# A change to a kernel

A Trainium2 kernel in raw Bass. Each change is traced through the code before it is run; then its result is given, and at the end why.

## The inputs

From the reference program:

~~~python
kernel_name = 'mk_decoder_preln_d1_seqx_r4_39f440'
~~~

The reference program's inputs, by name, type and shape:

~~~text
x: float32 [16, 128, 256]
ctx_1024: float32 [16, 128, 256]
L0_attn_W_qkv: float32 [256, 768]
L0_attn_W_proj: float32 [256, 256]
L0_attn_b_proj: float32 [256]
L0_attn_lambda_q1: float32 [8]
L0_attn_lambda_k1: float32 [8]
L0_attn_lambda_q2: float32 [8]
L0_attn_lambda_k2: float32 [8]
L0_attn_subln_w: float32 [16]
L0_xattn_Wq: float32 [256, 256]
L0_xattn_bq: float32 [256]
L0_xattn_Wk: float32 [256, 256]
L0_xattn_bk: float32 [256]
L0_xattn_Wv: float32 [256, 256]
L0_xattn_bv: float32 [256]
L0_xattn_Wf: float32 [256, 256]
L0_xattn_bf: float32 [256]
L0_ffn_router_w: float32 [256, 16]
L0_ffn_expert_bias: float32 [16]
L0_ffn_shared_w1: float32 [1, 256, 1024]
L0_ffn_shared_w2: float32 [1, 256, 1024]
L0_ffn_shared_w3: float32 [1, 1024, 256]
L0_ffn_routed_w1: float32 [16, 256, 256]
L0_ffn_routed_w2: float32 [16, 256, 256]
L0_ffn_routed_w3: float32 [16, 256, 256]
~~~

## The kernel

This version passes the check below. Parts that the changes do not touch are left out, as marked.

~~~python
from contextlib import ExitStack
import numpy as np
import concourse.bass as bass
from concourse import mybir
ALU = mybir.AluOpType
ACT = mybir.ActivationFunctionType
F32 = mybir.dt.float32
BF16 = mybir.dt.bfloat16
I32 = mybir.dt.int32
U32 = mybir.dt.uint32
AX_X = mybir.AxisListType.X
ds = bass.ds
P = 128
NB, D = 16, 256
T = NB * P
KT = D // P
H, HD = 16, 8
NMAP = 2 * H
VD = 2 * HD
VP = 32
LAMBDA_INIT = 0.8 - 0.6 * float(np.exp(-0.3 * 12))
EPS = 1e-5
FLT_MAX = float(np.finfo(np.float32).max)
SQ_MAX = (FLT_MAX / VD) ** 0.5 * (1 - 2.0 ** -20)
SUM_MAX = FLT_MAX / VD ** 2
TEMPERATURE = 8.0
NE, RH, SH = 16, 256, 1024
NT = 2 * T // P + NE
CB = 4
NC = NB // CB
CT = CB * P
PAIRS = [(0, 0), (0, 1), (1, 0), (1, 1), (0, 2), (2, 0)]
KQ = len(PAIRS) * HD
KM = KQ + 3
START = 4096
class Line:
    def __init__(self, eng, sem, step=1, hold=None):
        self.eng, self.sem, self.step, self.hold = eng, sem, step, hold
        self.base, self.k = 0, 0
    def mark(self, ins):
        ins.then_inc(self.sem, self.step)
        self.k += self.step
        return (self, self.base, self.k)
    def last(self):
        return (self, self.base, self.k)
    def wait(self, *tokens):
        for line, base, k in tokens:
            self.eng.wait_ge(line.sem, base + k)
            if self.hold is not None and not isinstance(base, int):
                self.eng.sem_inc(self.hold, 1)
    def settle(self):
        self.wait(self.last())
class Count:
    def __init__(self, eng, sem, step=1):
        self.sem, self.step = sem, step
        eng.sem_inc(sem, START)
    def up(self, ins):
        ins.then_inc(self.sem, self.step)
    def at(self, n):
        return (self, n * self.step, START + self.step)
class Loop:
    def __init__(self, nc, n, lines, name):
        self.nc, self.n, self.lines, self.name, self.per = nc, n, lines, name, PER[name]
    def __enter__(self):
        self.cm = self.nc.Fori(0, self.n)
        self.i = self.cm.__enter__()
        self.outer = [(l.base, l.k) for l in self.lines]
        for l, per in zip(self.lines, self.per):
            l.base, l.k = self.i * per + (l.base + l.k), 0
        return self.i
    def __exit__(self, *exc):
        if exc[0] is None:
            got = [l.k for l in self.lines]
            assert got == self.per, f"{self.name} marks per iteration: {got}"
        r = self.cm.__exit__(*exc)
        for l, per, (base, k) in zip(self.lines, self.per, self.outer):
            l.base, l.k = base, k + per * self.n
        return r
def decoder_layer(nc, x, ctx_1024, W_qkv, W_proj, b_proj, lq1, lk1, lq2, lk2, subln_w,
# ... lines 80 to 82 left out
    with es:
        def sb(name, shape, dt=F32, stack=es):
            return stack.enter_context(nc.sbuf_tensor(name, shape, dt))
        ps = es.enter_context(nc.psum_tensor("ps", [P, 8, 512], F32))
        def sem(name):
            return es.enter_context(nc.semaphore(name))
        V = Line(nc.vector, sem("done_vector"), hold=sem("hold_vector"))
        A = Line(nc.scalar, sem("done_scalar"))
        M = Line(nc.tensor, sem("done_tensor"))
        G = Line(nc.gpsimd, sem("done_gpsimd"), hold=sem("hold_gpsimd"))
        hold_sync = sem("hold_sync")
        Lw = Line(nc.sync, sem("loads_once"), 16, hold_sync)
        Lc = Line(nc.sync, sem("loads_of_chunk"), 16, hold_sync)
        Lm = Line(nc.sync, sem("loads_of_maxima"), 16, hold_sync)
# ... lines 97 to 100 left out
        lines = [V, A, M, G, Lw, Lc, Lm]
        turned, raised, flipped, lowered = (Count(nc.tensor, sem(n)) for n in ("turned", "raised", "flipped", "lowered"))
# ... lines 103 to 106 left out
        compute = [V, A, M, G]
        def join():
            marks = [l.last() for l in lines]
            for e in compute:
                e.wait(*marks)
            Lw.wait(*marks[:4])
        X = sb("X", [P, NB, D])
        ident = sb("ident", [P, P])
        identb = sb("identb", [P, P], BF16)
# ... lines 116 to 119 left out
        xT = sb("xT", [P, KT, CT])
# ... lines 121 to 131 left out
        neg_lam = sb("neg_lam", [P, 1])
# ... lines 133 to 135 left out
        WT = {n: sb("WT" + n, [P, KT, D], F32, p2) for n in ("q", "k", "v", "f")}
        Ob = sb("Ob", [P, NB, 4, 4, VD], F32, p2)
        def load(dst, src):
            return Lw.mark(nc.sync.dma_start(dst, src))
        def row(v, n):
            return v.rearrange("(o n) -> o n", o=1).to_broadcast([P, n])
# ... lines 142 to 156 left out
        def layernorm_T(c):
# ... lines 158 to 167 left out
            for j in range(CB):
# ... lines 169 to 171 left out
                if j >= 2:
                    M.wait(copied[j - 2])
                for k in range(KT):
                    r = nc.tensor.transpose(ps[:, j % 2, k * P:(k + 1) * P], xn[:, j, k * P:(k + 1) * P], ident[:, :])
                turned = M.mark(r)
                A.wait(turned)
                copied.append(A.mark(nc.scalar.activation(
                    xT[:, :, j * P:(j + 1) * P], ps[:, j % 2, 0:D].rearrange("p (k t) -> p k t", k=KT), ACT.Copy)))
# ... lines 180 to 189 left out
        for dst, src, n in ((bp_b, b_proj, D), (bv_b, bv, D), (bf_b, bf, D)):
# ... lines 191 to 197 left out
        zeroed = V.mark(nc.vector.memset(sub_c[:, :], 0.0))
        Lw.wait(V.last())
        for j in range(4):
            load(Wp[32 * j:32 * j + VD, :, :], W_proj.rearrange("(a j d) n -> j d a n", j=4, d=VD)[j])
# ... lines 202 to 204 left out
        G.mark(nc.gpsimd.affine_select(out=ident[:, :], in_=ident[:, :], compare_op=ALU.not_equal, fill=1.0,
                                       base=0, pattern=[[-1, P]], channel_multiplier=1))
        V.wait(G.last())
        V.mark(nc.vector.tensor_copy(identb[:, :], ident[:, :]))
        p1 = ExitStack()
        Wqkv = sb("Wqkv", [P, KT, 3 * D], F32, p1)
        Vt = sb("Vt", [P, NB, H, VD], F32, p1)
        p0 = ExitStack()
# ... lines 213 to 227 left out
        for i in range(2):
            V.mark(nc.vector.tensor_reduce(lw[:, i:i + 1], lam[:, 2 * i, :], AX_X, ALU.add))
        A.wait(V.last())
        A.mark(nc.scalar.activation(lw[:, 2:4], lw[:, 0:2], ACT.Exp))
        V.wait(A.last())
        V.mark(nc.vector.tensor_tensor(lw[:, 4:5], lw[:, 3:4], lw[:, 2:3], ALU.subtract))
        V.settle()
# ... lines 235 to 239 left out
        with ExitStack() as s1:
            part = sb("part", [P, 3, 4, CT], BF16, s1)
            rest = sb("rest", [P, 2, CT], F32, s1)
            with Loop(nc, NC, lines, "qkv") as c:
# ... lines 244 to 247 left out
                for f in range(4):
                    bank = 2 + f
                    for k in range(KT):
                        r = nc.tensor.matmul(ps[:, bank, :], Wqkv[:, k, f * P:(f + 1) * P], xT[:, k, :],
# ... lines 252 to 274 left out
                for q in range(3):
                    Lc.wait((first[3], second, third[3])[q])
                    Lc.mark(nc.sync.dma_start(qk_parts[q, :, :, ds(c * CT, CT)].rearrange("f p t -> p f t"),
                                              part[:, q, :, :]))
            join()
        with ExitStack() as s2:
            packs = [[sb(f"pack_{n}{u}", [64, NMAP, 2 * P], BF16, s2) for u in range(2)] for n in "qk"]
            Qp, Kp = packs
            Vs = sb("Vs", [P, 2, H, VP], F32, s2)
            nmax = sb("nmax", [P, 2, NMAP], F32, s2)
            mrest = sb("mrest", [P, 2, NMAP], F32, s2)
            mpart = sb("mpart", [P, 2, 3 * NMAP], BF16, s2)
            mT = sb("mT", [3 * NMAP, 2, P], BF16, s2)
            prob = sb("prob", [P, 4, 512], F32, s2)
            OT = sb("OT", [P, 2, 1024], F32, s2)
            rden = sb("rden", [P, 2, 4, 2, 4], F32, s2)
            o2 = sb("o2", [P, 4, 4, VD], F32, s2)
            o1 = sb("o1", [P, 4, 4, VD], F32, s2)
            for u in range(2):
                V.mark(nc.vector.memset(Kp[u][32:64, :, :], 1.0))
# ... lines 295 to 297 left out
            with Loop(nc, NC, lines, "attn") as c:
                join()
                landed = []
                for u in range(2):
                    for dst, f0, which in ((Qp, 0, 0), (Kp, 2, 1)):
                        for r, pr in enumerate(PAIRS):
                            src = qk_parts[pr[which], f0:f0 + 2, :, ds(c * CT + u * 2 * P, 2 * P)]
                            for f in range(2):
                                Lc.mark(nc.sync.dma_start(dst[u][r * HD:(r + 1) * HD, f * H:(f + 1) * H, :],
                                                          src[f].rearrange("(h d) t -> d h t", d=HD)))
                    landed.append(Lc.last())
                landed = [landed[1]] * 2
                maxed, mput, exped, pv_done, otr, vsd, comb = {}, {}, {}, {}, {}, {}, {}
                def scores(u, g):
                    lo = (u % 2) * P
                    M.wait(landed[u // 2])
                    n = u * 8 + g
                    if n >= 2:
                        M.wait(maxed[n - 2])
                    for m in range(4):
                        j = 4 * g + m
                        r = nc.tensor.matmul(ps[:, g % 2, m * P:(m + 1) * P], Qp[u // 2][0:KQ, j, lo:lo + P],
                                             Kp[u // 2][0:KQ, j, lo:lo + P], start=True, stop=True)
                    V.wait(M.mark(r))
                    maxed[n] = V.mark(nc.vector.tensor_reduce(
                        nmax[:, u % 2, 4 * g:4 * g + 4], ps[:, g % 2, :].rearrange("p (m t) -> p m t", m=4),
                        AX_X, ALU.max, negate=True))
                def put_max(u):
                    b, lo = u % 2, (u % 2) * P
                    if u >= 2:
                        V.wait(mput[u - 2][0])
                    V.settle()
                    V.mark(nc.vector.tensor_copy(mpart[:, b, 0:NMAP], nmax[:, b, :]))
                    V.settle()
                    V.mark(nc.vector.tensor_tensor(mrest[:, b, :], nmax[:, b, :], mpart[:, b, 0:NMAP], ALU.subtract))
                    V.settle()
                    V.mark(nc.vector.tensor_copy(mpart[:, b, NMAP:2 * NMAP], mrest[:, b, :]))
                    V.settle()
                    V.mark(nc.vector.tensor_tensor(mpart[:, b, 2 * NMAP:], mrest[:, b, :], mpart[:, b, NMAP:2 * NMAP],
                                                   ALU.subtract))
                    M.wait(V.last())
                    if u >= 1:
                        M.wait(mput[u - 1][1])
                    turned = M.mark(nc.tensor.transpose(ps[0:3 * NMAP, 7, 0:P // 2].bitcast(BF16), mpart[:, b, :],
                                                        identb[:, :]))
                    A.wait(turned)
                    if u >= 2:
                        A.wait(mput[u - 2][2])
                    copied = A.mark(nc.scalar.activation(mT[:, b, :], ps[0:3 * NMAP, 7, 0:P // 2].bitcast(BF16), ACT.Copy))
                    Lm.wait(copied)
                    for q in range(3):
                        put = Lm.mark(nc.sync.dma_start(Qp[u // 2][KQ + q:KQ + q + 1, :, lo:lo + P],
                                                        mT[q * NMAP:(q + 1) * NMAP, b, :]))
                    mput[u] = (turned, copied, put)
                def exps(u, g):
                    lo, n = (u % 2) * P, u * 8 + g
                    bank = 2 + n % 3
                    M.wait(mput[u][2])
                    if n >= 3:
                        M.wait(exped[n - 3])
                    for hh in range(2):
                        for m in range(2):
                            j = m * H + 2 * g + hh
                            r = nc.tensor.matmul(ps[:, bank, (2 * hh + m) * P:(2 * hh + m + 1) * P],
                                                 Kp[u // 2][0:KM, j, lo:lo + P], Qp[u // 2][0:KM, j, lo:lo + P],
                                                 start=True, stop=True)
                    A.wait(M.mark(r))
                    if n >= 4:
                        A.wait(pv_done[n - 4])
                    exped[n] = A.mark(nc.scalar.activation(prob[:, n % 4, :], ps[:, bank, :], ACT.Exp, scale=HD ** -0.5))
                def values(u):
                    if u >= 2:
                        G.wait(pv_done[(u - 2) * 8 + 7])
                    vsd[u] = G.mark(nc.gpsimd.tensor_copy(
                        Vs[:, u % 2, :, 0:VD], Vt[:, ds(c * CB + u, 1), :, :].rearrange("p o h d -> p (o h) d")))
                def pv(u, g):
                    n, bank = u * 8 + g, 5 + g // 4
                    M.wait(exped[n], vsd[u])
                    if u >= 1 and g % 4 == 0:
                        M.wait(otr[(u - 1, g // 4)])
                    for hh in range(2):
                        h = 2 * g + hh
                        q, col = 32 * (h % 4), (h // 4 % 2) * 2 * P
                        r = nc.tensor.matmul(ps[q:q + VP, bank, col:col + 2 * P], Vs[:, u % 2, h, :],
                                             prob[:, n % 4, hh * 2 * P:(hh + 1) * 2 * P], start=True, stop=True,
                                             tile_position=(0, q))
                    pv_done[n] = M.mark(r)
                def turn(u, half):
                    V.wait(pv_done[u * 8 + half * 4 + 3])
                    if u >= 2:
                        V.wait(comb[u - 2])
                    otr[(u, half)] = V.mark(nc.vector.transpose(OT[:, u % 2, half * 512:(half + 1) * 512],
                                                                ps[:, 5 + half, :]))
                def combine(u):
                    o = OT[:, u % 2, :].rearrange("p (a m k d) -> p a m k d", a=4, m=2, k=4)
                    if u >= 2:
                        V.wait(comb[u - 2])
                    V.settle()
                    rd = rden[:, u % 2, :, :, :]
                    for m in range(2):
                        V.mark(nc.vector.reciprocal(rd[:, :, m, :], o[:, :, m, :, VD]))
                    V.settle()
                    V.mark(nc.vector.tensor_scalar(rd[:, :, 1, :], rd[:, :, 1, :], neg_lam[:, 0:1], None, ALU.mult))
                    G.wait(V.last())
                    def by(m):
                        return rd[:, :, m, :].unsqueeze(3).to_broadcast([P, 4, 4, VD])
                    G.mark(nc.gpsimd.tensor_tensor(o1[:, :, :, :], o[:, :, 0, :, 0:VD], by(0), ALU.mult))
                    G.mark(nc.gpsimd.tensor_tensor(o2[:, :, :, :], o[:, :, 1, :, 0:VD], by(1), ALU.mult))
                    G.settle()
                    comb[u] = G.mark(nc.gpsimd.tensor_tensor(
                        Ob[:, ds(c * CB + u, 1), :, :, :].rearrange("p o a k d -> p (o a k d)"),
                        o1[:, :, :, :].rearrange("p a k d -> p (a k d)"),
                        o2[:, :, :, :].rearrange("p a k d -> p (a k d)"), ALU.add))
                    G.settle()
                LEAD = 4
                values(0)
                for g in range(8):
                    scores(0, g)
                put_max(0)
                for u in range(CB):
                    if u + 1 < CB:
                        values(u + 1)
                        for g in range(LEAD):
                            scores(u + 1, g)
                    for g in range(8):
                        exps(u, g)
                        if u + 1 < CB and g + LEAD < 8:
                            scores(u + 1, g + LEAD)
                        if g == 8 - LEAD and u + 1 < CB:
                            put_max(u + 1)
                        if g >= 1:
                            pv(u, g - 1)
                        if g == 4 + 1:
                            turn(u, 0)
                    pv(u, 7)
                    turn(u, 1)
                    combine(u)
            join()
        p1.close()
        if upto == 2:
            fin = Lw.mark(nc.sync.dma_start(dbg, Ob[:, :, :, :, :].rearrange("p b a k d -> p (b a k d)")))
            nc.sync.wait_ge(Lw.sem, Lw.k)
            return
        wts = ExitStack()
        def wt(name, shape):
            return wts.enter_context(nc.sbuf_tensor(name, shape, F32, side="right"))
# ... lines 444 to 449 left out
        with ExitStack() as s3:
# ... lines 451 to 467 left out
            with Loop(nc, NC, lines, "cross") as c:
# ... lines 469 to 473 left out
                V.mark(nc.vector.tensor_scalar(sq[:, :, :], sq[:, :, :], -SQ_MAX, None, ALU.max))
                A.wait(V.last())
                A.mark(nc.scalar.activation(sq[:, :, :], sq[:, :, :], ACT.Square))
                V.wait(A.last())
                V.mark(nc.vector.tensor_reduce(va[:, :], sq[:, :, :], AX_X, ALU.add))
                V.settle()
# ... lines 480 to 490 left out
                o_turned = V.mark(nc.vector.transpose(oT[:, :, :, :].rearrange("p b a t -> p (b a t)"),
                                                    ONp[:, :, :, :].rearrange("p b a d -> p (b a d)")))
                M.wait(o_turned)
                for j in range(CB):
                    for a in range(4):
# ... lines 496 to 504 left out
                V.settle()
                M.wait(Lc.last())
                G.wait(Lc.last())
                cc = []
                for j in range(CB):
# ... lines 510 to 518 left out
                xr = layernorm_T(c)
                M.wait(cc[-1], xr[-1], V.last())
                for i, (dst, w, b, src) in enumerate(((kT, "k", bk_c, cT), (qT, "q", bq_c, xT))):
                    for e in range(KT):
# ... lines 523 to 545 left out
                V.mark(nc.vector.tensor_scalar(nm[:, :], nm[:, :], 1.0 / TEMPERATURE, None, ALU.mult))
                A.wait(V.last())
                for j in range(CB):
                    A.mark(nc.scalar.activation(pr_[:, j, :], ps[:, j, 0:P], ACT.Exp, scale=1.0 / TEMPERATURE,
                                                bias=nm[:, j:j + 1], accum_out=den[:, j:j + 1]))
                V.wait(A.last())
                V.mark(nc.vector.reciprocal(den[:, :], den[:, :]))
                V.settle()
                for j in range(CB):
                    V.mark(nc.vector.tensor_scalar(pr_[:, j, :], pr_[:, j, :], den[:, j:j + 1], None, ALU.mult))
                    M.wait(V.last())
                    A.wait(M.mark(nc.tensor.transpose(ps[:, 4, j * P:(j + 1) * P], pr_[:, j, :], ident[:, :])))
                tp = A.mark(nc.scalar.activation(pT[:, :, :].rearrange("p b t -> p (b t)"), ps[:, 4, :], ACT.Copy))
                M.wait(tp)
                for j in range(CB):
# ... lines 561 to 571 left out
                    V.mark(nc.vector.tensor_tensor(fo[:, j, :], ps[:, 4 + j, 0:D], bf_b[:, :], ALU.add))
                A.wait(V.last())
                A.mark(nc.scalar.activation(fo[:, :, :], fo[:, :, :], ACT.Gelu))
                G.wait(A.last())
                G.mark(nc.gpsimd.tensor_tensor(fo[:, :, :], fo[:, :, :], Cx[:, :, :], ALU.add))
                G.settle()
# ... lines 578 to 580 left out
        if upto == 3:
            fin = Lw.mark(nc.sync.dma_start(dbg, X[:, :, :].rearrange("p b d -> p (b d)")))
            nc.sync.wait_ge(Lw.sem, Lw.k)
            return
        p2.close()
        with ExitStack() as s4:
            Wr = sb("Wr", [P, KT, NE], F32, s4)
            eb = sb("eb", [P, NE], F32, s4)
            XN = sb("XN", [P, NB, D], F32, s4)
# ... lines 590 to 616 left out
            with ExitStack() as sr:
# ... lines 618 to 623 left out
                before = sb("before", [P, NB + 1, NE], F32, sr)
# ... lines 625 to 647 left out
                def vec(ins):
                    V.mark(ins)
                    V.settle()
                def wide(v):
                    return v[:, :].unsqueeze(1).to_broadcast([P, NB, NE])
                def per_token(v):
                    return v.unsqueeze(2).to_broadcast([P, NB, NE])
                def flat(v):
                    return v[:, :, :].rearrange("p j e -> p (j e)")
# ... lines 657 to 685 left out
                for i, chosen in enumerate((first, second)):
                    vec(nc.vector.tensor_tensor(eq[:, :, :], slot[:, :, :], chosen[:, :, :], ALU.mult))
                    vec(nc.vector.tensor_reduce(top[:, :], eq[:, :, :], AX_X, ALU.add))
                    vec(nc.vector.tensor_copy(slot_i[:, i, :], top[:, :]))
                G.wait(V.last())
                G.wait(Lz.last())
                for i in range(2):
                    for b in range(NB):
# ... lines 694 to 706 left out
            for e in compute:
                e.wait(Lx.last())
            def shared(c):
                join()
                Lc.mark(nc.sync.dma_start(xT[:, :, :], xT_all[ds(c, 1), :, :, :].rearrange("o p k t -> p (o k) t")))
                M.wait(Lc.last())
                had = {}
                for f in range(SH // P):
# ... lines 715 to 744 left out
            def turn_x(n, p):
                Lc.wait(turned.at(n - 2))
                fetched[p].up(nc.sync.dma_start(xg[:, p, :], x_slots[ds(n * P, P), :]))
                M.wait(fetched[p].at((n - p) // 2), xcopied.at(n - 2))
                for k in range(KT):
                    r = nc.tensor.transpose(ps[:, p, k * P:(k + 1) * P], xg[:, p, k * P:(k + 1) * P], ident[:, :])
                turned.up(r)
                A.wait(turned.at(n), raised.at(n - 2))
                xcopied.up(nc.scalar.activation(xt[:, p, :, :].rearrange("p k t -> p (k t)"), ps[:, p, 0:D], ACT.Copy))
            def raise_(n, p):
                e = nc.tensor.value_load(expert_of[0:1, ds(n, 1)], min_val=0, max_val=NE - 1)
                M.wait(xcopied.at(n), gated.at(n - 2))
                for k in range(KT):
                    r = nc.tensor.matmul(ps[:, 2 + p, :], xt[:, p, k, :],
                                         W12[:, ds(e, 1), k, :].rearrange("p o f -> p (o f)"),
                                         start=(k == 0), stop=(k == KT - 1))
                raised.up(r)
                A.wait(raised.at(n), flipped.at(n - 2))
                acted.up(nc.scalar.activation(sa[:, p, :], ps[:, 2 + p, 0:RH], ACT.Silu))
                V.wait(acted.at(n))
                gated.up(nc.vector.tensor_tensor(sa[:, p, :], sa[:, p, :], ps[:, 2 + p, RH:2 * RH], ALU.mult))
            def flip(n, p):
                M.wait(gated.at(n), hcopied.at(n - 2))
                for k in range(KT):
                    r = nc.tensor.transpose(ps[:, 4 + p, k * P:(k + 1) * P], sa[:, p, k * P:(k + 1) * P], ident[:, :])
                flipped.up(r)
                A.wait(flipped.at(n), lowered.at(n - 2))
                hcopied.up(nc.scalar.activation(ht[:, p, :, :].rearrange("p k t -> p (k t)"), ps[:, 4 + p, 0:D], ACT.Copy))
            def lower(n, p):
                e = nc.tensor.value_load(expert_of[0:1, ds(n, 1)], min_val=0, max_val=NE - 1)
                M.wait(hcopied.at(n), yput.at(n - 2))
                for k in range(KT):
                    r = nc.tensor.matmul(ps[:, 6 + p, 0:D], ht[:, p, k, :],
                                         W3[:, ds(e, 1), k, :].rearrange("p o f -> p (o f)"),
                                         start=(k == 0), stop=(k == KT - 1))
                lowered.up(r)
                V.wait(lowered.at(n), stored[p].at((n - p) // 2 - 1))
                yput.up(nc.vector.tensor_copy(yo[:, p, :], ps[:, 6 + p, 0:D]))
                A.wait(yput.at(n))
                stored[p].up(nc.scalar.dma_start(y_slots[ds(n * P, P), :], yo[:, p, :]))
            turn_x(0, 0)
# ... lines 786 to 802 left out
            yg = sb("yg", [P, 4, D], F32, s4)
            G.wait(stored[0].at(NT // 2 - 1), stored[1].at(NT // 2 - 1))
            with Loop(nc, NC // 2, lines, "shared") as c:
                shared(c + NC // 2)
            join()
            added = {}
            for b in range(NB):
# ... lines 810 to 821 left out
                if b % CB == CB - 1:
                    Lc.wait(V.last())
                    Lc.mark(nc.sync.dma_start(out.rearrange("b p d -> p b d")[:, b + 1 - CB:b + 1, :],
                                              X[:, b + 1 - CB:b + 1, :]))
            nc.sync.wait_ge(Lc.sem, Lc.base + Lc.k)
            join()
        wts.close()
PER = {
    "qkv": [32, 12, 12, 4, 0, 48, 0],
    "attn": [68, 36, 100, 16, 0, 768, 192],
# ... lines 832 to 835 left out
_INS = ['x', 'ctx_1024', 'L0_attn_W_qkv', 'L0_attn_W_proj', 'L0_attn_b_proj', 'L0_attn_lambda_q1',
# ... lines 837 to 840 left out
def scratch(nc):
    return [nc.dram_tensor("qk_parts", (3, 4, P, T), BF16, kind="Internal").ap(),
            nc.dram_tensor("xT_all", (NC, P, KT, CT), F32, kind="Internal").ap(),
            nc.dram_tensor("x_slots", (NT * P, D), F32, kind="Internal").ap(),
            nc.dram_tensor("y_slots", (NT * P, D), F32, kind="Internal").ap()]
def kernel(**inputs):
# ... lines 847 to 850 left out
    for name in _INS:
        a = np.ascontiguousarray(inputs[name])
        arrays[f"in_{name}_dram"] = a
        args.append(nc.dram_tensor(f"in_{name}_dram", a.shape, F32, kind="ExternalInput").ap())
    args.append(nc.dram_tensor("out_0_dram", (NB, P, D), F32, kind="ExternalOutput").ap())
# ... lines 856 to 860 left out
~~~

## The check

Each version is built for the chip and then run in the instruction-level simulator with its race detector on. The run must end, and the outputs must be finite and agree with the reference within bounds. A version can fail by a data race, a semaphore race, a deadlock, NaN or inf, wrong values, a read of memory that it has not written, or a refusal by the build. The simulator fills memory that was never written with NaN and refuses most reads of bytes that still belong to an earlier tile.

## Change 1, to the kernel above

~~~diff
--- before.py
+++ after.py
@@ -29,7 +29,13 @@
 CB = 4
 NC = NB // CB
 CT = CB * P
-PAIRS = [(0, 0), (0, 1), (1, 0), (1, 1), (0, 2), (2, 0)]
+PAIRS = [(0, 0), (0, 1), (0, 2), (1, 0), (1, 1), (2, 0)]
+Q_RUNS = [(r, pr[0], 1) for r, pr in enumerate(PAIRS)]
+K_RUNS = [(0, 0, 3), (3, 0, 2), (5, 0, 1)]
+FETCHES = len(Q_RUNS) + len(K_RUNS) + 1
+HU = H // 2
+MU = 2 * HU
+UNITS, LEAD = 4, 3
 KQ = len(PAIRS) * HD
 KM = KQ + 3
 START = 4096
@@ -51,11 +57,11 @@
     def settle(self):
         self.wait(self.last())
 class Count:
-    def __init__(self, eng, sem, step=1):
-        self.sem, self.step = sem, step
+    def __init__(self, eng, sem, step=1, inc=None):
+        self.sem, self.step, self.inc = sem, step, inc or step
         eng.sem_inc(sem, START)
     def up(self, ins):
-        ins.then_inc(self.sem, self.step)
+        ins.then_inc(self.sem, self.inc)
     def at(self, n):
         return (self, n * self.step, START + self.step)
 class Loop:
@@ -237,6 +243,23 @@
                                        ALU.mult, ALU.mult))
         join()
         p0.close()
+        Wqk = sb("Wqk", [P, KT, 4, HD, MU], F32, p1)
+        for f in range(4):
+            for k in range(KT):
+                for m in range(2):
+                    c0 = f // 2 * D + m * P + f % 2 * HU * HD
+                    V.mark(nc.vector.tensor_copy(Wqk[:, k, f, :, m * HU:(m + 1) * HU],
+                                                 Wqkv[:, k, c0:c0 + HU * HD].rearrange("p (h d) -> p d h", d=HD)))
+        s2 = ExitStack()
+        Qp, Kp = ([sb(f"pack_{n}{u}", [P, MU, 2 * P], BF16, s2) for u in range(UNITS)] for n in "qk")
+        nothing = sb("nothing", [3, MU * 2 * P], BF16, s2)
+        G.mark(nc.gpsimd.memset(nothing[:, :], 0.0))
+        for u in range(UNITS):
+            G.mark(nc.gpsimd.memset(Qp[u][32:, :, :], 0.0))
+            G.mark(nc.gpsimd.memset(Kp[u][32:, :, :], 0.0))
+        G.settle()
+        for u in range(UNITS):
+            G.mark(nc.gpsimd.memset(Kp[u][32:KM, :, :], 1.0))
         with ExitStack() as s1:
             part = sb("part", [P, 3, 4, CT], BF16, s1)
             rest = sb("rest", [P, 2, CT], F32, s1)
@@ -248,7 +271,7 @@
                 for f in range(4):
                     bank = 2 + f
                     for k in range(KT):
-                        r = nc.tensor.matmul(ps[:, bank, :], Wqkv[:, k, f * P:(f + 1) * P], xT[:, k, :],
+                        r = nc.tensor.matmul(ps[:, bank, :], Wqk[:, k, f, :, :].rearrange("p d m -> p (d m)"), xT[:, k, :],
                                              start=(k == 0), stop=(k == KT - 1))
                     made = M.mark(r)
                     A.wait(made)
@@ -274,165 +297,172 @@
                         Vt[:, ds(c * CB + j, 1), :, :].rearrange("p o h d -> p (o h d)"), ps[:, 6 + j % 2, 0:D], ACT.Copy)))
                 for q in range(3):
                     Lc.wait((first[3], second, third[3])[q])
-                    Lc.mark(nc.sync.dma_start(qk_parts[q, :, :, ds(c * CT, CT)].rearrange("f p t -> p f t"),
-                                              part[:, q, :, :]))
+                    for n in range(2):
+                        Lc.mark(nc.sync.dma_start(
+                            qk_parts[ds(c * 2 + n, 1), :, q, :, :, :].rearrange("o f d m t -> (o d m) f t"),
+                            part[:, q, :, n * 2 * P:(n + 1) * 2 * P]))
             join()
-        with ExitStack() as s2:
-            packs = [[sb(f"pack_{n}{u}", [64, NMAP, 2 * P], BF16, s2) for u in range(2)] for n in "qk"]
-            Qp, Kp = packs
-            Vs = sb("Vs", [P, 2, H, VP], F32, s2)
-            nmax = sb("nmax", [P, 2, NMAP], F32, s2)
-            mrest = sb("mrest", [P, 2, NMAP], F32, s2)
-            mpart = sb("mpart", [P, 2, 3 * NMAP], BF16, s2)
-            mT = sb("mT", [3 * NMAP, 2, P], BF16, s2)
-            prob = sb("prob", [P, 4, 512], F32, s2)
-            OT = sb("OT", [P, 2, 1024], F32, s2)
-            rden = sb("rden", [P, 2, 4, 2, 4], F32, s2)
-            o2 = sb("o2", [P, 4, 4, VD], F32, s2)
-            o1 = sb("o1", [P, 4, 4, VD], F32, s2)
-            for u in range(2):
-                V.mark(nc.vector.memset(Kp[u][32:64, :, :], 1.0))
+        with s2:
+            Vs = sb("Vs", [P, 4, HU, VP], F32, s2)
+            nmax = sb("nmax", [P, 4, MU], F32, s2)
+            mrest = sb("mrest", [P, 4, MU], F32, s2)
+            mpart = sb("mpart", [P, 4, 3 * MU], BF16, s2)
+            mT = sb("mT", [3 * MU, 4, P], BF16, s2)
+            prob = sb("prob", [P, 8, 512], F32, s2)
+            OT = sb("OT", [P, 2, 512], F32, s2)
+            rden = sb("rden", [P, 2, 4, 4], F32, s2)
+            o12 = sb("o12", [P, 2, 2, 4 * VD], F32, s2)
+            scored, m_turned, s_done, pv_done = (Count(nc.tensor, sem(n))
+                                                 for n in ("scored", "max_turned", "s_done", "pv_done"))
+            maxed, o_turned, inverted = (Count(nc.vector, sem(n)) for n in ("maxed", "o_turned", "inverted"))
+            mcopied, exped = (Count(nc.scalar, sem(n)) for n in ("max_copied", "exped"))
+            chained, parted, valued, weighed, combined = (Count(nc.gpsimd, sem(n)) for n in
+                                                          ("chained", "parted", "valued", "weighed", "combined"))
+            packed = [Count(nc.sync, sem(f"packed{u}"), 16 * FETCHES, 16) for u in range(UNITS)]
+            mput = [Count(nc.sync, sem(f"max_put{q}"), 16 * 3, 16) for q in range(4)]
             G.mark(nc.gpsimd.memset(Vs[:, :, :, :], 0.0))
             G.settle()
             G.mark(nc.gpsimd.memset(Vs[:, :, :, VD:VD + 1], 1.0))
-            with Loop(nc, NC, lines, "attn") as c:
-                join()
-                landed = []
-                for u in range(2):
-                    for dst, f0, which in ((Qp, 0, 0), (Kp, 2, 1)):
-                        for r, pr in enumerate(PAIRS):
-                            src = qk_parts[pr[which], f0:f0 + 2, :, ds(c * CT + u * 2 * P, 2 * P)]
-                            for f in range(2):
-                                Lc.mark(nc.sync.dma_start(dst[u][r * HD:(r + 1) * HD, f * H:(f + 1) * H, :],
-                                                          src[f].rearrange("(h d) t -> d h t", d=HD)))
-                    landed.append(Lc.last())
-                landed = [landed[1]] * 2
-                maxed, mput, exped, pv_done, otr, vsd, comb = {}, {}, {}, {}, {}, {}, {}
-                def scores(u, g):
-                    lo = (u % 2) * P
-                    M.wait(landed[u // 2])
-                    n = u * 8 + g
-                    if n >= 2:
-                        M.wait(maxed[n - 2])
+            join()
+            def fetch(i, k):
+                n, half, k = i * 2 + k // 2, k % 2, k
+                Lw.wait(s_done.at((i * 4 + (k - UNITS)) * 8 + 7))
+                u = k % UNITS
+                for buf, f, runs in ((Qp[u], half, Q_RUNS), (Kp[u], 2 + half, K_RUNS)):
+                    for r0, p0, np_ in runs:
+                        packed[u].up(nc.sync.dma_start(
+                            buf[r0 * HD:(r0 + np_) * HD, :, :].rearrange("p m t -> p (m t)"),
+                            qk_parts[ds(n, 1), f, p0:p0 + np_, :, :, :].rearrange("o q d m t -> (o q d) (m t)")))
+                packed[u].up(nc.sync.dma_start(Qp[u][KQ:KM, :, :].rearrange("p m t -> p (m t)"), nothing[:, :]))
+            def scores(i, j):
+                u, lo = j // 2 % UNITS, (j % 2) * P
+                for g in range(4):
+                    n = (i * 8 + j) * 4 + g
+                    M.wait(*([packed[u].at(i + j // 8)] if g == 0 else []), maxed.at(n - 2))
                     for m in range(4):
-                        j = 4 * g + m
-                        r = nc.tensor.matmul(ps[:, g % 2, m * P:(m + 1) * P], Qp[u // 2][0:KQ, j, lo:lo + P],
-                                             Kp[u // 2][0:KQ, j, lo:lo + P], start=True, stop=True)
-                    V.wait(M.mark(r))
-                    maxed[n] = V.mark(nc.vector.tensor_reduce(
-                        nmax[:, u % 2, 4 * g:4 * g + 4], ps[:, g % 2, :].rearrange("p (m t) -> p m t", m=4),
-                        AX_X, ALU.max, negate=True))
-                def put_max(u):
-                    b, lo = u % 2, (u % 2) * P
-                    if u >= 2:
-                        V.wait(mput[u - 2][0])
-                    V.settle()
-                    V.mark(nc.vector.tensor_copy(mpart[:, b, 0:NMAP], nmax[:, b, :]))
-                    V.settle()
-                    V.mark(nc.vector.tensor_tensor(mrest[:, b, :], nmax[:, b, :], mpart[:, b, 0:NMAP], ALU.subtract))
-                    V.settle()
-                    V.mark(nc.vector.tensor_copy(mpart[:, b, NMAP:2 * NMAP], mrest[:, b, :]))
-                    V.settle()
-                    V.mark(nc.vector.tensor_tensor(mpart[:, b, 2 * NMAP:], mrest[:, b, :], mpart[:, b, NMAP:2 * NMAP],
-                                                   ALU.subtract))
-                    M.wait(V.last())
-                    if u >= 1:
-                        M.wait(mput[u - 1][1])
-                    turned = M.mark(nc.tensor.transpose(ps[0:3 * NMAP, 7, 0:P // 2].bitcast(BF16), mpart[:, b, :],
-                                                        identb[:, :]))
-                    A.wait(turned)
-                    if u >= 2:
-                        A.wait(mput[u - 2][2])
-                    copied = A.mark(nc.scalar.activation(mT[:, b, :], ps[0:3 * NMAP, 7, 0:P // 2].bitcast(BF16), ACT.Copy))
-                    Lm.wait(copied)
-                    for q in range(3):
-                        put = Lm.mark(nc.sync.dma_start(Qp[u // 2][KQ + q:KQ + q + 1, :, lo:lo + P],
-                                                        mT[q * NMAP:(q + 1) * NMAP, b, :]))
-                    mput[u] = (turned, copied, put)
-                def exps(u, g):
-                    lo, n = (u % 2) * P, u * 8 + g
-                    bank = 2 + n % 3
-                    M.wait(mput[u][2])
-                    if n >= 3:
-                        M.wait(exped[n - 3])
-                    for hh in range(2):
-                        for m in range(2):
-                            j = m * H + 2 * g + hh
-                            r = nc.tensor.matmul(ps[:, bank, (2 * hh + m) * P:(2 * hh + m + 1) * P],
-                                                 Kp[u // 2][0:KM, j, lo:lo + P], Qp[u // 2][0:KM, j, lo:lo + P],
-                                                 start=True, stop=True)
-                    A.wait(M.mark(r))
-                    if n >= 4:
-                        A.wait(pv_done[n - 4])
-                    exped[n] = A.mark(nc.scalar.activation(prob[:, n % 4, :], ps[:, bank, :], ACT.Exp, scale=HD ** -0.5))
-                def values(u):
-                    if u >= 2:
-                        G.wait(pv_done[(u - 2) * 8 + 7])
-                    vsd[u] = G.mark(nc.gpsimd.tensor_copy(
-                        Vs[:, u % 2, :, 0:VD], Vt[:, ds(c * CB + u, 1), :, :].rearrange("p o h d -> p (o h) d")))
-                def pv(u, g):
-                    n, bank = u * 8 + g, 5 + g // 4
-                    M.wait(exped[n], vsd[u])
-                    if u >= 1 and g % 4 == 0:
-                        M.wait(otr[(u - 1, g // 4)])
-                    for hh in range(2):
-                        h = 2 * g + hh
-                        q, col = 32 * (h % 4), (h // 4 % 2) * 2 * P
-                        r = nc.tensor.matmul(ps[q:q + VP, bank, col:col + 2 * P], Vs[:, u % 2, h, :],
-                                             prob[:, n % 4, hh * 2 * P:(hh + 1) * 2 * P], start=True, stop=True,
-                                             tile_position=(0, q))
-                    pv_done[n] = M.mark(r)
-                def turn(u, half):
-                    V.wait(pv_done[u * 8 + half * 4 + 3])
-                    if u >= 2:
-                        V.wait(comb[u - 2])
-                    otr[(u, half)] = V.mark(nc.vector.transpose(OT[:, u % 2, half * 512:(half + 1) * 512],
-                                                                ps[:, 5 + half, :]))
-                def combine(u):
-                    o = OT[:, u % 2, :].rearrange("p (a m k d) -> p a m k d", a=4, m=2, k=4)
-                    if u >= 2:
-                        V.wait(comb[u - 2])
-                    V.settle()
-                    rd = rden[:, u % 2, :, :, :]
+                        r = nc.tensor.matmul(ps[:, g % 2, m * P:(m + 1) * P], Qp[u][:, 4 * g + m, lo:lo + P],
+                                             Kp[u][:, 4 * g + m, lo:lo + P], start=True, stop=True)
+                    scored.up(r)
+                    V.wait(*([parted.at(i * 8 + (j - 4))] if g == 0 else []), scored.at(n))
+                    maxed.up(nc.vector.tensor_reduce(nmax[:, j % 4, 4 * g:4 * g + 4],
+                                                     ps[:, g % 2, :].rearrange("p (m t) -> p m t", m=4),
+                                                     AX_X, ALU.max, negate=True))
+                    yield
+            def split_max(i, j):
+                q, s = j % 4, i * 8 + j
+                G.wait(maxed.at(s * 4 + 3), m_turned.at(s - 4))
+                chained.up(nc.gpsimd.tensor_copy(mpart[:, q, 0:MU], nmax[:, q, :]))
+                G.wait(chained.at(s * 3))
+                chained.up(nc.gpsimd.tensor_tensor(mrest[:, q, :], nmax[:, q, :], mpart[:, q, 0:MU], ALU.subtract))
+                G.wait(chained.at(s * 3 + 1))
+                chained.up(nc.gpsimd.tensor_copy(mpart[:, q, MU:2 * MU], mrest[:, q, :]))
+                G.wait(chained.at(s * 3 + 2))
+                parted.up(nc.gpsimd.tensor_tensor(mpart[:, q, 2 * MU:], mrest[:, q, :], mpart[:, q, MU:2 * MU],
+                                                  ALU.subtract))
+            def turn_max(i, j):
+                q, u, lo, s = j % 4, j // 2 % UNITS, (j % 2) * P, i * 8 + j
+                M.wait(parted.at(s), mcopied.at(s - 1))
+                m_turned.up(nc.tensor.transpose(ps[0:3 * MU, 7, 0:P // 2].bitcast(BF16), mpart[:, q, :], identb[:, :]))
+                A.wait(m_turned.at(s), mput[q].at(i * 2 + (j // 4 - 1)))
+                mcopied.up(nc.scalar.activation(mT[:, q, :], ps[0:3 * MU, 7, 0:P // 2].bitcast(BF16), ACT.Copy))
+                Lw.wait(mcopied.at(s))
+                for k in range(3):
+                    mput[q].up(nc.sync.dma_start(Qp[u][KQ + k:KQ + k + 1, :, lo:lo + P], mT[k * MU:(k + 1) * MU, q, :]))
+            def exps(i, j, g):
+                u, lo, s = j // 2 % UNITS, (j % 2) * P, i * 8 + j
+                n = s * 4 + g
+                M.wait(*([mput[j % 4].at(i * 2 + j // 4)] if g == 0 else []), exped.at(n - 2))
+                for hh in range(2):
                     for m in range(2):
-                        V.mark(nc.vector.reciprocal(rd[:, :, m, :], o[:, :, m, :, VD]))
-                    V.settle()
-                    V.mark(nc.vector.tensor_scalar(rd[:, :, 1, :], rd[:, :, 1, :], neg_lam[:, 0:1], None, ALU.mult))
-                    G.wait(V.last())
-                    def by(m):
-                        return rd[:, :, m, :].unsqueeze(3).to_broadcast([P, 4, 4, VD])
-                    G.mark(nc.gpsimd.tensor_tensor(o1[:, :, :, :], o[:, :, 0, :, 0:VD], by(0), ALU.mult))
-                    G.mark(nc.gpsimd.tensor_tensor(o2[:, :, :, :], o[:, :, 1, :, 0:VD], by(1), ALU.mult))
-                    G.settle()
-                    comb[u] = G.mark(nc.gpsimd.tensor_tensor(
-                        Ob[:, ds(c * CB + u, 1), :, :, :].rearrange("p o a k d -> p (o a k d)"),
-                        o1[:, :, :, :].rearrange("p a k d -> p (a k d)"),
-                        o2[:, :, :, :].rearrange("p a k d -> p (a k d)"), ALU.add))
-                    G.settle()
-                LEAD = 4
-                values(0)
-                for g in range(8):
-                    scores(0, g)
-                put_max(0)
-                for u in range(CB):
-                    if u + 1 < CB:
-                        values(u + 1)
-                        for g in range(LEAD):
-                            scores(u + 1, g)
-                    for g in range(8):
-                        exps(u, g)
-                        if u + 1 < CB and g + LEAD < 8:
-                            scores(u + 1, g + LEAD)
-                        if g == 8 - LEAD and u + 1 < CB:
-                            put_max(u + 1)
-                        if g >= 1:
-                            pv(u, g - 1)
-                        if g == 4 + 1:
-                            turn(u, 0)
-                    pv(u, 7)
-                    turn(u, 1)
-                    combine(u)
-            join()
+                        k = m * HU + 2 * g + hh
+                        r = nc.tensor.matmul(ps[:, 2 + g % 2, (2 * hh + m) * P:(2 * hh + m + 1) * P],
+                                             Kp[u][:, k, lo:lo + P], Qp[u][:, k, lo:lo + P], start=True, stop=True)
+                s_done.up(r)
+                A.wait(s_done.at(n), pv_done.at(s * 2 + (g // 2 - 4)))
+                exped.up(nc.scalar.activation(prob[:, (j % 2) * 4 + g, :], ps[:, 2 + g % 2, :], ACT.Exp,
+                                              scale=HD ** -0.5))
+            def values(i, j):
+                h0, s = (j // 2 % 2) * HU, i * 8 + j
+                G.wait(pv_done.at(s * 2 - 7))
+                valued.up(nc.gpsimd.tensor_copy(
+                    Vs[:, j % 4, :, 0:VD],
+                    Vt[:, ds(i * 4 + (j // 4 * 2 + j % 2), 1), h0:h0 + HU, :].rearrange("p o h d -> p (o h) d")))
+            def pv(i, j, a):
+                s = i * 8 + j
+                M.wait(exped.at(s * 4 + (2 * a + 1)), valued.at(s), o_turned.at(s - 2))
+                for h in range(4):
+                    r = nc.tensor.matmul(ps[VP * h:VP * (h + 1), 5 + j % 2, a * 2 * P:(a + 1) * 2 * P],
+                                         Vs[:, j % 4, 4 * a + h, :],
+                                         prob[:, (j % 2) * 4 + 2 * a + h // 2, h % 2 * 2 * P:(h % 2 + 1) * 2 * P],
+                                         start=True, stop=True, tile_position=(0, VP * h))
+                pv_done.up(r)
+            def turn_o(i, j):
+                p, s = j % 2, i * 8 + j
+                V.wait(pv_done.at(s * 2 + 1), combined.at(s - 2))
+                o_turned.up(nc.vector.transpose(OT[:, p, :], ps[:, 5 + p, :]))
+                V.wait(o_turned.at(s))
+                inverted.up(nc.vector.reciprocal(rden[:, p, :, :],
+                                                 OT[:, p, :].rearrange("p (a k d) -> p a k d", a=4, k=4)[:, :, :, VD]))
+            def combine(i, j):
+                p, a0, s = j % 2, (j // 2 % 2) * 2, i * 8 + j
+                o = OT[:, p, :].rearrange("p (a m k d) -> p a m k d", a=2, m=2, k=4)
+                rd = rden[:, p, :, :].rearrange("p (a m) k -> p a m k", a=2)
+                G.wait(inverted.at(s))
+                weighed.up(nc.gpsimd.tensor_scalar(rd[:, :, 1, :], rd[:, :, 1, :], neg_lam[:, 0:1], None, ALU.mult))
+                G.wait(weighed.at(s * 2))
+                for m in range(2):
+                    r = nc.gpsimd.tensor_tensor(o12[:, m, :, :].rearrange("p a (k d) -> p a k d", k=4),
+                                                o[:, :, m, :, 0:VD],
+                                                rd[:, :, m, :].unsqueeze(3).to_broadcast([P, 2, 4, VD]), ALU.mult)
+                weighed.up(r)
+                G.wait(weighed.at(s * 2 + 1))
+                combined.up(nc.gpsimd.tensor_tensor(
+                    Ob[:, ds(i * 4 + (j // 4 * 2 + j % 2), 1), a0:a0 + 2, :, :].rearrange("p o a k d -> p (o a k d)"),
+                    o12[:, 0, :, :].rearrange("p a d -> p (a d)"), o12[:, 1, :, :].rearrange("p a d -> p (a d)"), ALU.add))
+            def step(i, j, left=LEAD):
+                ahead = scores(i, j + LEAD) if left >= LEAD else None
+                first_step = i == 0 and j == 0 and isinstance(i, int)
+                if left >= LEAD - 1:
+                    split_max(i, j + LEAD - 1)
+                if left >= 1:
+                    values(i, j + 1)
+                for g in range(4):
+                    exps(i, j, g)
+                    if ahead:
+                        next(ahead)
+                    if g == 0 and not first_step:
+                        pv(i, j - 1, 1)
+                        turn_o(i, j - 1)
+                        combine(i, j - 1)
+                    if g == 2:
+                        pv(i, j, 0)
+                        if left >= LEAD - 1:
+                            turn_max(i, j + LEAD - 1)
+            for k in range(UNITS):
+                fetch(0, k)
+            values(0, 0)
+            for j in range(LEAD):
+                for _ in scores(0, j):
+                    pass
+                if j < LEAD - 1:
+                    split_max(0, j)
+                if j >= 1:
+                    turn_max(0, j - 1)
+            step(0, 0)
+            STEPS = 2 * NB
+            with nc.Fori(0, STEPS // 8 - 1) as i:
+                for j in range(1, 9):
+                    step(i, j)
+                    if j % 2 == 0:
+                        fetch(i, j // 2 + UNITS - 1)
+            for s in range(STEPS - 7, STEPS):
+                step(STEPS // 8 - 1, s % 8, min(LEAD, STEPS - 1 - s))
+            last = (STEPS // 8 - 1, 7)
+            pv(*last, 1)
+            turn_o(*last)
+            combine(*last)
+            for e in compute + [Lw]:
+                e.wait(combined.at(STEPS - 1))
         p1.close()
         if upto == 2:
             fin = Lw.mark(nc.sync.dma_start(dbg, Ob[:, :, :, :, :].rearrange("p b a k d -> p (b a k d)")))
@@ -827,8 +857,7 @@
             join()
         wts.close()
 PER = {
-    "qkv": [32, 12, 12, 4, 0, 48, 0],
-    "attn": [68, 36, 100, 16, 0, 768, 192],
+    "qkv": [32, 12, 12, 4, 0, 96, 0],
     "cross": [70, 23, 36, 2, 0, 16, 0],
     "router": [24, 5, 5, 0, 0, 32, 0],
     "shared": [12, 8, 12, 0, 0, 16, 0],
@@ -839,7 +868,7 @@
         'L0_ffn_router_w', 'L0_ffn_expert_bias', 'L0_ffn_shared_w1', 'L0_ffn_shared_w2', 'L0_ffn_shared_w3',
         'L0_ffn_routed_w1', 'L0_ffn_routed_w2', 'L0_ffn_routed_w3']
 def scratch(nc):
-    return [nc.dram_tensor("qk_parts", (3, 4, P, T), BF16, kind="Internal").ap(),
+    return [nc.dram_tensor("qk_parts", (NB // 2, 4, 3, HD, MU, 2 * P), BF16, kind="Internal").ap(),
             nc.dram_tensor("xT_all", (NC, P, KT, CT), F32, kind="Internal").ap(),
             nc.dram_tensor("x_slots", (NT * P, D), F32, kind="Internal").ap(),
             nc.dram_tensor("y_slots", (NT * P, D), F32, kind="Internal").ap()]
~~~

### Trace

**Step 1. Hunks in order.**
- Constants: PAIRS reordered; Q_RUNS, K_RUNS, FETCHES, HU=8, MU=16, UNITS=4, LEAD=3.
- `Count`: separate `inc` and `step`.
- Before qkv: `Wqk` in p1; `Qp`/`Kp` (8 packs, [128,16,256] bf16) and `nothing` in s2; Pool memsets.
- qkv: stationary operand from `Wqk`; six stores per chunk instead of three.
- Attention: new tiles, 14 compute Counts and 8 DMA Counts, a generator pipeline over 32 half-head steps, banks 0-3 and 5-7; closing `join()` replaced by waits on `combined`.
- PER: qkv Lc 96, attn gone. Scratch `qk_parts` becomes (8,4,3,8,16,256).

**Step 2. Are the split pairs consistent?** Query parts are 0,0,0,1,1,2 and key parts 0,1,2,0,1,0. K_RUNS gives 0-2 at rows 0-23, 0-1 at rows 24-39, and 0 at rows 40-47. This matches. FETCHES = 6+3+1 = 10, and `fetch` issues exactly ten DMAs of 16, so step 160 is right.

**Step 3. Layout of Wqk and qk_parts.** `c0 = f // 2 * D + m * P + f % 2 * HU * HD`: for f=3, m=1 this is 256+128+64 = 448, the key columns of map 1, heads 8-15. The output partition is d*16 + m*8 + h, and the store uses `(o d m)`, 128 rows against `part`'s 128. Merging a size-1 `o` of foreign stride also occurs in `xT_all[ds(c,1)...]` as `(o k)`, which builds. Lc marks: 3*2*16 = 96, equal to PER.

Who orders the V copies of Wqk before the qkv matmuls? `layernorm_T` is partly left out. Its printed lines make M transpose `xn`; the lines that compute xn and the wait before the transpose are not shown. No guess is made on them.

**Step 4. Memsets.** `memset(Qp[u][32:, :, :], 0.0)` and the same for Kp address partitions 32-127, 96 of them from start 32. The older memset was `[32:64]`. Is 96 from 32 a legal engine operand? The Trainium skill does not say how many partitions a start at 32 allows; its page on SBUF says only that partitions come from dim 0. This stays open as a build risk. `Kp[u][32:KM]` is 19 partitions from 32. It follows `G.settle()`, so ones land after zeros. Rows 0-47 of both come from fetch; Kp rows 48-50 are ones, Qp rows 48-50 come from `nothing`; rows 51-127 are zero. All 128 rows are written before a matmul reads them.

**Step 5. Space and lifetimes.** Old packs took 4*16 KiB, new ones 8*8 KiB, both 64 KiB. Net additions are about 8 (nothing), 4 (Wqk), 8 (prob), less 4 (OT). Printed tiles come to roughly 170 KiB; the total cannot be formed because declarations are left out. s1 closes before the rest of s2 opens, and `join()` lies between.

**Step 6. Does sync see qk_parts landed?** `join()` makes Lw wait only on `marks[:4]`, not Lc. The first join leaves compute engines waiting on Lc; then G marks the Vs memsets, and the second `join()` makes sync wait for those marks. The last stores are therefore landed before `fetch(0, k)`. This closes it.

**Step 7. Fetch and slots.** `fetch(i,k)` waits `s_done.at((i*4+(k-UNITS))*8+7)`. k=0,i=0: index -25, value 4072, met by START. After step (0,2), fetch(0,4) waits index 7, the last exps matmul of step 1, already issued. It targets pair 2, slot 0. After (2,8), fetch(2,7) is pair 7, half 1, the last entry. Sixteen fetches cover 32 steps. `scores(i,11)` uses slot 1 and `packed[1].at(i+1)`, issued after step 4. Two groups on one packed semaphore never overlap, because s_done follows M's wait on the prior group.

**Step 8. Maxima.** split_max has three `chained.up` and one `parted.up`, with waits at s*3, s*3+1 and s*3+2. mpart reuse waits m_turned(s-4); nmax reuse waits parted(s-4); bank 7 waits mcopied(s-1); mT reuse waits the previous mput of its quarter. For (i,10), q=2, the put index is 2i+2 and the wait 2i+1. Exps at (i+1,2) wait index 2(i+1), the same value. Row writes touch only the columns `lo`, whose scores finished before parted, while the other block reads different columns.

**Step 9. PSUM banks.** Scores use 0/1 with maxed(n-2), exps use 2/3 with exped(n-2), and pv uses 5/6 with o_turned(s-2). The V transpose waits pv_done(2s+1). Its 128x512 read is covered by 4 heads x 32 rows and two 256-column halves. No group accumulates, so a `start=True` clearing bits in the bank harms nothing.

**Step 10. prob and Vs.** prob slot (j%2)*4+g reuse waits pv_done(2s-4+g//2), the reader of step s-2. Head 4a+h reads slot 2a+h//2, half h%2, where exps put it. Vs reuse waits pv_done(2s-7), the last read of s-4.

**Step 11. Combine.** Only the second of two Pool products carries `weighed.up(r)`. Is the first visible to the add? Each Q7 is strict FIFO on its own 16 partitions, and completion of the second needs all cores, so `weighed.at(s*2+1)` covers both. o12 reuse: the next `weighed.at(s*2)` comes from an instruction behind the previous add. OT and rden reuse wait combined(s-2) before V writes. Ob indices: (2,8) combines (2,7), block 11; the final step gives block 15, a0=2.

**Step 12. Deadlock.** In a middle step j, M runs exps0, scores0(j+3), pv(j-1,1), exps1, scores1, exps2, scores2, pv(j,0), turn_max(j+2), exps3, scores3. G runs split_max(j+2), values(j+1), combine(j-1). split_max needs reduces issued in step j-1, and turn_max needs parted, ahead of combine on G. V's turn_o(j-1) needs pv issued after scores0 only. The sync fetch waits on the previous step. No cycle appears. Startup: turn_max(0) and (1) precede step 0, which makes (2). Tail: s=28 scores 31, s=29 splits and turns 31, s=30 loads values for 31. The generator's fourth `next` runs g=3 fully.

**Step 13. Leaving attention.** All engines and sync wait combined(31). That follows all exps, pv, transposes, mputs and fetches through waits already listed, so p1's bytes are free. Marks on the Lines stay unchanged by the raw `Fori`.

**Step 14. New Pool operands.** In attention Pool reads SBUF only: nmax, mpart, mrest, Vt, OT, rden, neg_lam and o12. No operand lies in PSUM. bf16 output from fp32 keeps the residual scheme, since each remainder is taken from the rounded part.

**Step 15. Weighing.** No race, cycle or uncovered read was found in printed lines. The open points are the 96-partition memset from partition 32, the SBUF total and the unseen wait behind Wqk. The riskiest new access is the fetch over a pack still in use, closed by `Lw.wait(s_done.at(...))`. The forecast is a pass, with a build refusal as the main alternative.

Verdict before the run: it passes the check (chance of passing: 66 in 100).

### Result

The version was refused by the build.

~~~text
AssertionError: Memset output 0 (pack_q0) accesses 96 partitions starting at partition 32; an SBUF/PSUM operand of a non-DMA instruction must start at partition 0 (up to 128 partitions), 64 (up to 64) or 32 or 96 (up to 32)
  line 886, in kernel: decoder_layer(nc, *args)
  line 258, in decoder_layer: G.mark(nc.gpsimd.memset(Qp[u][32:, :, :], 0.0))
~~~

## Trying a fix

Step 4 left this open as a build risk. The message refuses `pack_q0`: 96 partitions from 32, where 32 are allowed. The `Kp` memset repeats the slip. Zeros must still reach rows 51-127, so both memsets start at 0; the 19-row ones memset is legal.

~~~diff
--- before.py
+++ after.py
@@ -256,6 +256,6 @@
         G.mark(nc.gpsimd.memset(nothing[:, :], 0.0))
         for u in range(UNITS):
-            G.mark(nc.gpsimd.memset(Qp[u][32:, :, :], 0.0))
-            G.mark(nc.gpsimd.memset(Kp[u][32:, :, :], 0.0))
+            G.mark(nc.gpsimd.memset(Qp[u][:, :, :], 0.0))
+            G.mark(nc.gpsimd.memset(Kp[u][:, :, :], 0.0))
         G.settle()
         for u in range(UNITS):
~~~

A start at partition 0 may cover all 128, so both refusals go. The added zeros in rows 0-31 precede the fetches, because sync waits on the Pool marks in `join()`. Mark counts and space stay the same, and the ones still follow `G.settle()`. The remaining risk is a fault hidden behind the early refusal: the SBUF total, the left-out wait behind `Wqk`, or a race in the new pipeline. A pass is more likely than not. Chance of passing: 71 in 100.

The patched version was refused by the build.

~~~text
ValueError: Cannot take boolean of RuntimeValue at compile time! Try & or | instead
  line 886, in kernel: decoder_layer(nc, *args)
  line 455, in decoder_layer: step(i, j)
  line 424, in step: first_step = i == 0 and j == 0 and isinstance(i, int)
~~~

### A second try, on top of the first

The memset refusal is gone; the build now reaches a second fault that it hid. Line 455 is the `step(i, j)` call inside `nc.Fori`, where `i` is a runtime value. `first_step = i == 0 and j == 0 and isinstance(i, int)` evaluates `i == 0` first, and `and` asks for the truth of that comparison, which exists only on the chip. The type test stands last, too late to guard it. `step(0, 0)` before the loop passed because its `i` is an int. The change added this line. A repair has to keep the comparison from being evaluated for a loop index while still skipping the previous step's work at step 0. Putting `isinstance(i, int)` first does both. The other printed tests in the pipeline, on `g`, `j`, `left` and `ahead`, use build-time values.

~~~diff
--- before.py
+++ after.py
@@ -422,5 +422,5 @@
             def step(i, j, left=LEAD):
                 ahead = scores(i, j + LEAD) if left >= LEAD else None
-                first_step = i == 0 and j == 0 and isinstance(i, int)
+                first_step = isinstance(i, int) and i == 0 and j == 0
                 if left >= LEAD - 1:
                     split_max(i, j + LEAD - 1)
~~~

For a loop index `first_step` becomes False before any comparison, so `pv`, `turn_o` and `combine` of the previous step are issued; for `step(0, 0)` it stays True, and for the tail it is False. No count or space changes. The build has now allocated the printed attention tiles and traced the startup. Unseen so far are the runtime-indexed accesses and waits from the attention loop on, later allocations, and the simulator's race checks. A pass is somewhat more likely than before. Chance of passing: 77 in 100.

The patched version passed the check.

The last run confirms both repairs for the check, though the patched version was not run on a chip. The whole-pack memsets cure the operand fault, and `isinstance(i, int)` placed first cures the build-time test, with step 0 still skipping the previous step's work. Nothing of the change is given up; rows 0-31 are merely zeroed as well. The wait behind `Wqk` is in left-out lines and was not tested alone.

## Why change 1 failed

Two build rules decide. The first comes from the build's first message: the start partition of a non-DMA operand in SBUF or PSUM bounds how many partitions it may cover. Before the change the packs had 64 rows, so the memset of `Kp[u][32:64, :, :]` stayed at the bound.

The second: a comparison with a `Fori` index that is a runtime value is known only at run time, so Python's `and` cannot decide on it. The old attention loop branched only on `u`, `g` and other Python integers, never on its index `c`.

On a chip. The build refuses this version, so no program exists and nothing reaches a chip.

On a chip. The build refuses this version, so no program exists and nothing reaches a chip.

The trace in hindsight. Step 4 reached the exact operand, "96 of them from start 32", and left it as a "build risk"; step 15 carried it only as the main alternative to a pass. The printed code held a hint: the passing kernel's `Kp[u][32:64, :, :]` takes exactly 32 partitions from 32. The slice is decided by constants, so it fails on every build or on none, and deserved more weight than the unseen wait behind `Wqk`.

No step looked at `first_step`. Step 12 went through startup, a middle step and the tail for deadlock, but did not ask what type `i` has in each. The order of the three terms in that line settled the second refusal.

Step 5's net items hold: `OT` saves 4 KiB, while `nothing` adds 8, `Wqk` 4 and `prob` 8, about 16 KiB net from these. The patched version keeps the attention pipeline of steps 7 to 13 and passed, so the check found no race, deadlock or wrong value in it.

To carry over. When a change widens a tile's partition dimension or opens a slice such as `[32:, ...]`, compute start and count for each compute-engine operand: from 32 or 96 at most 32 partitions, from 64 at most 64, from 0 at most 128, and no other start is allowed. When a helper is called with both Python integers and a loop index, check every `if`, `and` and `or` in it with the index, and put the type test first.
